# Image tokens through two attention layers, each followed by gated experts

A Trainium2 kernel in raw Bass, and a series of changes to it. Each change is traced through the code, then its result is given.

The kernel runs as a chain of phases, each opening its own semaphores and Block, and all but the last its own tiles: token building into H, a ReLU attention (b_), a softmax attention (c_), the layer-0 features and experts, a differential attention (e_), the layer-1 features and experts, and the output copy. Within a phase each engine in use runs its own instruction stream, most of them as Fori loops over 8 groups of 512 tokens, with two groups (STREAMS) in flight in several phases. The PE writes the eight PSUM banks of PS, DVE and ACT empty them, Pool does the -0.5 powers and some elementwise work, and SP moves data by DMA. Inside a phase, order comes from semaphores; in the loops their counts grow with the trip number, so a wait there names the n-th increment of its producer. phase_block clears a phase's semaphores on Pool after its Block has closed, and then runs an all-engine barrier.

## The inputs

The reference program's inputs, by name, type and shape:

~~~text
x: float32 [64, 1, 128, 128]
L0_tok_W: float32 [7, 64]
L0_tok_b: float32 [64]
L0_attn_Wq: float32 [64, 64]
L0_attn_Wk: float32 [64, 64]
L0_attn_Wv: float32 [64, 64]
L0_attn_Wo: float32 [64, 64]
L0_ffn_ln1_w: float32 [64]
L0_ffn_ln2_w: float32 [64]
L0_ffn_wq: float32 [64, 64]
L0_ffn_wk: float32 [32, 64]
L0_ffn_wv: float32 [32, 64]
L0_ffn_wo: float32 [64, 64]
L0_ffn_router_w: float32 [8, 64]
L0_ffn_w1: float32 [8, 170, 64]
L0_ffn_w2: float32 [8, 64, 170]
L0_ffn_w3: float32 [8, 170, 64]
L1_attn_Wq: float32 [64, 256]
L1_attn_Wkv: float32 [64, 512]
L1_attn_Wout: float32 [256, 64]
L1_attn_bout: float32 [64]
L1_attn_Wg: float32 [64, 256]
L1_attn_bg: float32 [256]
L1_attn_lq1: float32 [16]
L1_attn_lk1: float32 [16]
L1_attn_lq2: float32 [16]
L1_attn_lk2: float32 [16]
L1_attn_ln_gamma: float32 [32]
L1_attn_ln_beta: float32 [32]
L1_ffn_router_w: float32 [8, 64]
L1_ffn_w1: float32 [8, 682, 64]
L1_ffn_w2: float32 [8, 64, 682]
L1_ffn_w3: float32 [8, 682, 64]
~~~

## The kernel

This version passes the check below. Parts that the changes do not touch are left out, as marked.

~~~python
import math
import numpy as np
import concourse.bass as bass
from concourse import mybir
from contextlib import ExitStack
B = 64
IMG = 128
SIDE = 8
L = SIDE * SIDE
C = 64
P = 128
NTOK = B * L
NT = NTOK // P
GT = 4
NG = NT // GT
GTOK = GT * P
GB = GTOK // L
NF = 7
NOP = 4
NE = 8
HID0, HID1 = 170, 682
NH0, HD = 4, 16
NH1 = 8
DV = 32
LAMBDA_INIT = 0.8 - 0.6 * math.exp(-0.3)
LN_EPS, RMS_EPS = 1e-5, 1e-6
WSCALE = 64.0
STREAMS = 2
MAPS = [(0, 0), (1, 0), (0, 1), (1, 1), (3, 2), (2, 3), (3, 3)]
def constants():
# ... lines 31 to 63 left out
    add("cos_sin", np.concatenate([np.tile(np.cos(angle), (NH0, 1)), np.tile(np.sin(angle), (NH0, 1))]))
# ... lines 65 to 75 left out
    add("first", np.tile(np.arange(NE, 0, -1.0), (P, 1)))
    cols, at = {}, 0
    for name, a in parts.items():
        cols[name] = (at, at + a.shape[1])
        at += a.shape[1]
    return np.concatenate(list(parts.values()), 1).astype(np.float32), cols
def build(nc, d, out, cols):
    F32, F16 = mybir.dt.float32, mybir.dt.float16
    ALU, ACT, AX = mybir.AluOpType, mybir.ActivationFunctionType, mybir.AxisListType
    with ExitStack() as top:
        def tile(ctx, name, shape, dt=F32):
            return ctx.enter_context(nc.sbuf_tensor(name, shape, dt))
        phase_sems = []
        def sem(ctx, name):
            s = ctx.enter_context(nc.semaphore(name))
            if ctx is not top:
                phase_sems.append(s)
            return s
        def phase_block(ctx):
            def clear():
                for s in phase_sems:
                    nc.gpsimd.sem_clear(s)
                phase_sems.clear()
                nc.all_engine_barrier()
            ctx.callback(clear)
            return ctx.enter_context(nc.Block())
        def bc(ap, dims):
            return ap.unsqueeze(2).broadcast_to(list(ap.shape) + [dims])
        def over(ap, n):
            return ap.unsqueeze(1).broadcast_to([ap.shape[0], n, ap.shape[1]])
        PS = top.enter_context(nc.psum_tensor("PS", [P, 8, 512], F32))
        H = tile(top, "H", [P, NT, C])
        KC = tile(top, "KC", [P, sum(b - a for a, b in [cols[k] for k in cols])])
        def k(name, rows=P):
            a, b = cols[name]
            return KC[0:rows, a:b]
# ... lines 112 to 118 left out
        WQKV = tile(top, "WQKV", [C, 768])
        WG = tile(top, "WG", [C + 1, 256])
        WOUT = tile(top, "WOUT", [P, 2, C])
        RW = tile(top, "RW", [C, 2, NE])
        LNW = tile(top, "LNW", [C, 2])
        BTOK = tile(top, "BTOK", [P, C])
        BOUT = tile(top, "BOUT", [P, C])
        GAMMA = tile(top, "GAMMA", [P, DV])
        BETA = tile(top, "BETA", [P, DV])
        LAM = tile(top, "LAM", [P, 1])
        NHALF = tile(top, "NHALF", [P, NT * 8])
        consts_ok = sem(top, "consts_ok")
        with ExitStack() as ctx:
            IM = tile(ctx, "IM", [P, B, IMG])
            A1 = tile(ctx, "A1", [P, B, NOP * SIDE])
            A2 = tile(ctx, "A2", [NOP * SIDE, NOP, B * SIDE])
            WT = tile(ctx, "WT", [NF, C])
            WX = tile(ctx, "WX", [NOP * SIDE, NOP, C])
            WD = tile(ctx, "WD", [NOP * SIDE, NOP, SIDE, C])
            HT = tile(ctx, "HT", [P, NG // 2, SIDE * C])
            RAW = tile(ctx, "RAW", [C, 7, C])
            WKR = tile(ctx, "WKR", [32, C])
            WV0R = tile(ctx, "WV0R", [C, 32])
            VM = tile(ctx, "VM", [C, NH1])
            LQ = tile(ctx, "LQ", [P, 4, HD])
            LP = tile(ctx, "LP", [P, 2, HD])
            LS = tile(ctx, "LS", [P, 2])
            LE = tile(ctx, "LE", [P, 2])
            tok_dram = nc.dram_tensor("tok_scratch", (NTOK, C), F32, kind="Internal").ap()
            NIM = 8
            img_in = [sem(ctx, f"img_in{i}") for i in range(B // NIM)]
            consts_in, weights_in = sem(ctx, "consts_in"), sem(ctx, "weights_in")
            prep_mm, prep_done, w_step = sem(ctx, "prep_mm"), sem(ctx, "prep_done"), sem(ctx, "w_step")
            lam_exp = sem(ctx, "lam_exp")
            rows_mm, rows_copied = sem(ctx, "rows_mm"), sem(ctx, "rows_copied")
            cols_mm, cols_copied = sem(ctx, "cols_mm"), sem(ctx, "cols_copied")
            tok_mm, tok_ready, tok_out, tok_in = (sem(ctx, n) for n in ("tok_mm", "tok_ready", "tok_out", "tok_in"))
            wd_ready = sem(ctx, "wd_ready")
            NWL = 20
            block = phase_block(ctx)
            @block.sync
            def _(sp):
                sp.dma_start(KC[:], d["consts"]).then_inc(consts_in, 16)
                sp.dma_start(WT[:], d["L0_tok_W"]).then_inc(consts_in, 16)
                for i in range(B // NIM):
                    sp.dma_start(IM[:, i * NIM:(i + 1) * NIM, :],
                                 d["x"][i * NIM:(i + 1) * NIM].rearrange("b r c -> r b c")).then_inc(img_in[i], 16)
                tok_rows = tok_dram.rearrange("(t p x) c -> t p (x c)", p=P, x=SIDE)
                for t in range(NG // 2):
                    sp.wait_ge(tok_ready, t + 1)
                    sp.dma_start(tok_rows[t], HT[:, t, :]).then_inc(tok_out, 16)
                sp.wait_ge(tok_out, 16 * (NG // 2))
                sp.dma_start(H[:], tok_dram.rearrange("(t p) c -> p t c", p=P)).then_inc(tok_in, 16)
                sp.wait_ge(tok_in, 16)
            @block.scalar
            def _(act):
                for dst, name in ((RAW[:, 0, :], "L0_attn_Wq"), (RAW[:, 1, :], "L0_attn_Wk"), (RAW[:, 2, :], "L0_attn_Wv"),
                                  (RAW[:, 3, :], "L0_attn_WoT"), (RAW[:, 4, :], "L0_ffn_wq"), (WKR[:], "L0_ffn_wk"),
                                  (WV0R[:], "L0_ffn_wvT"), (WO0[:], "L0_ffn_woT"), (WQKV[:], "L1_qkv"), (WG[:], "L1_gate"),
                                  (WOUT[:], "L1_out"), (RW[:], "router"), (LNW[:], "ln_w"), (BTOK[:], "tok_b"),
                                  (BOUT[:], "bout"), (GAMMA[:], "gamma"), (BETA[:], "beta"), (LQ[:], "lam_q")):
                    act.dma_start(dst, d[name]).then_inc(weights_in, 16)
                act.wait_ge(w_step, 3)
                nc.scalar.activation(LE[:], LS[:], ACT.Exp).then_inc(lam_exp, 1)
                for i in range(B // 16):
                    act.wait_ge(rows_mm, i + 1)
                    nc.scalar.activation(A1[:, i * 16:(i + 1) * 16, :].rearrange("p b o -> p (b o)"),
                                         PS[:, i % 4, :], ACT.Copy).then_inc(rows_copied, 1)
                    act.wait_ge(cols_mm, i + 1)
                    nc.scalar.activation(A2[:, :, i * P:(i + 1) * P].rearrange("p o (b y) -> p b o y", b=16),
                                         PS[0:32, 4 + i % 2, :].rearrange("p (b o y) -> p b o y", o=NOP, y=SIDE),
                                         ACT.Copy).then_inc(cols_copied, 1)
# ... lines 191 to 225 left out
            def _(dve):
                dve.wait_ge(weights_in, 16 * 18)
                nc.vector.memset(NHALF[:], -0.5).then_inc(consts_ok, 1)
                nc.vector.tensor_tensor(LP[:], LQ[:, 0::2, :], LQ[:, 1::2, :], ALU.mult).then_inc(w_step, 1)
                dve.wait_ge(w_step, 1)
# ... lines 231 to 252 left out
                for t in range(NG // 2):
                    dve.wait_ge(tok_mm, t + 1)
                    nc.vector.tensor_tensor(HT[:, t, :].rearrange("p (x c) -> p x c", x=SIDE),
                                            PS[:, t, :].rearrange("p (x c) -> p x c", x=SIDE),
                                            over(BTOK[:], SIDE), ALU.add).then_inc(tok_ready, 1)
        X2 = tile(top, "X2", [P, NT, C])
        XS = tile(top, "XS", [P, NTOK], F16)
        LG = tile(top, "LG", [P, NT, NE])
        GATES = tile(top, "GATES", [P, NE, NT])
        def wait_apart(pe, what, n):
            n = pe.snap(pe.to_reg(n))
            pe.wait_ge(consts_ok, 1)
            pe.wait_ge(what, n)
        class Norm:
            def __init__(self, ctx, name):
                for f, shape in (("total", [GT]), ("cen", [GT, C]), ("sq", [GT, C]), ("ssq", [GT]), ("var", [GT]),
                                 ("rstd", [GT]), ("z", [GT, C])):
                    self.__dict__[f] = tile(ctx, f"{name}_{f}", [P, STREAMS] + shape)
                for f in ("total_ok", "cen_ok", "sq_ok", "ssq_ok", "var_ok", "rstd_ok", "z_ok"):
                    self.__dict__[f] = sem(ctx, f"{name}_{f}")
            def centre(self, dve, s, n, src):
                nc.vector.tensor_reduce(self.total[:, s], src, op=ALU.add, axis=AX.X).then_inc(self.total_ok, 1)
                dve.wait_ge(self.total_ok, n)
                nc.vector.scalar_tensor_tensor(out=self.cen[:, s], in0=bc(self.total[:, s], C), scalar=-1.0 / C,
                                               in1=src, op0=ALU.mult, op1=ALU.add).then_inc(self.cen_ok, 1)
            def square(self, act, s, n):
                act.wait_ge(self.cen_ok, n)
                nc.scalar.activation(self.sq[:, s], self.cen[:, s], ACT.Square).then_inc(self.sq_ok, 1)
            def variance(self, dve, s, n, eps):
                dve.wait_ge(self.sq_ok, n)
                nc.vector.tensor_reduce(self.ssq[:, s], self.sq[:, s], op=ALU.add, axis=AX.X).then_inc(self.ssq_ok, 1)
                dve.wait_ge(self.ssq_ok, n)
                nc.vector.tensor_scalar(self.var[:, s], self.ssq[:, s], 1.0 / C, eps, ALU.mult, ALU.add).then_inc(self.var_ok, 1)
            def power(self, pool, s, n):
                pool.wait_ge(self.var_ok, n)
                nc.gpsimd.tensor_tensor(self.rstd[:, s], self.var[:, s], NHALF[:, 0:GT], ALU.pow).then_inc(self.rstd_ok, 1)
            def scale(self, dve, s, n):
                dve.wait_ge(self.rstd_ok, n)
                nc.vector.tensor_tensor(self.z[:, s], self.cen[:, s], bc(self.rstd[:, s], C), ALU.mult).then_inc(self.z_ok, 1)
        def tiles(a, g):
            return a[:, bass.ds(g * GT, GT), :]
        with ExitStack() as ctx:
            ln = Norm(ctx, "b_ln")
            zT = tile(ctx, "b_zT", [C, STREAMS, GTOK])
            uT = tile(ctx, "b_uT", [C, STREAMS, GTOK])
            val = tile(ctx, "b_val", [P, STREAMS, GT, C])
            att = tile(ctx, "b_att", [P, STREAMS, GT, P])
            zT_mm, zT_ok, u_mm, u_ok, v_mm, v_ok, sc_mm, att_ok, ctx_mm, h_ok = (
                sem(ctx, "b_" + n) for n in ("zT_mm", "zT_ok", "u_mm", "u_ok", "v_mm", "v_ok", "sc_mm", "att_ok", "ctx_mm", "h_ok"))
            block = phase_block(ctx)
            @block.vector
            def _(dve):
                with dve.Fori(0, NG // STREAMS) as it:
                    ns = [it * STREAMS + s + 1 for s in range(STREAMS)]
                    hs = [tiles(H, it * STREAMS + s) for s in range(STREAMS)]
                    for s, n in enumerate(ns):
                        ln.centre(dve, s, n, hs[s])
                    for s, n in enumerate(ns):
                        ln.variance(dve, s, n, LN_EPS)
                    for s, n in enumerate(ns):
                        ln.scale(dve, s, n)
                    for s, n in enumerate(ns):
                        dve.wait_ge(v_mm, n)
                        nc.vector.tensor_copy(val[:, s], PS[:, 4 * s + 2, 0:GT * C].rearrange("p (t c) -> p t c", c=C)).then_inc(v_ok, 1)
                    for s, n in enumerate(ns):
                        dve.wait_ge(sc_mm, n)
                        nc.vector.scalar_tensor_tensor(
                            out=att[:, s], in0=PS[:, 4 * s + 3, :].rearrange("p (t l) -> p t l", l=P), scalar=0.0,
                            in1=over(k("lin_mask"), GT), op0=ALU.max, op1=ALU.mult).then_inc(att_ok, 1)
                    for s, n in enumerate(ns):
                        dve.wait_ge(ctx_mm, n)
                        nc.vector.tensor_tensor(hs[s], hs[s], PS[:, 4 * s, 0:GT * C].rearrange("p (t c) -> p t c", c=C),
                                                ALU.add).then_inc(h_ok, 1)
            @block.scalar
            def _(act):
                with act.Fori(0, NG // STREAMS) as it:
                    ns = [it * STREAMS + s + 1 for s in range(STREAMS)]
                    for s, n in enumerate(ns):
                        ln.square(act, s, n)
                    for s, n in enumerate(ns):
                        act.wait_ge(zT_mm, n)
                        nc.scalar.activation(zT[:, s], PS[0:C, 4 * s, :], ACT.Copy).then_inc(zT_ok, 1)
                    for s, n in enumerate(ns):
                        act.wait_ge(u_mm, n)
                        nc.scalar.activation(uT[:, s], PS[0:C, 4 * s + 1, :], ACT.Copy).then_inc(u_ok, 1)
            @block.gpsimd
            def _(pool):
                with pool.Fori(0, NG // STREAMS) as it:
                    for s in range(STREAMS):
                        ln.power(pool, s, it * STREAMS + s + 1)
            @block.tensor
            def _(pe):
                with pe.Fori(0, NG // STREAMS) as it:
                    ns = [it * STREAMS + s + 1 for s in range(STREAMS)]
                    for s, n in enumerate(ns):
                        wait_apart(pe, ln.z_ok, n)
                        for t in range(GT):
                            last = nc.tensor.transpose(PS[0:C, 4 * s, t * P:(t + 1) * P], ln.z[:, s, t, :], ident)
# ... lines 351 to 371 left out
        with ExitStack() as ctx:
# ... lines 373 to 387 left out
            yT = tile(ctx, "c_yT", [C, STREAMS, GTOK])
            names = ("vz_ok", "rq_ok", "rr_ok", "nz_ok", "nT_mm", "nT_ok", "q_mm", "k_mm", "v_mm", "q_ok", "k_ok", "kr_mm",
                     "kb_ok", "vb_ok", "sc_mm", "sm_ok", "mx_ok", "sub_ok", "exp_ok", "eT_mm", "eT_ok", "av_mm", "rs_ok", "y_ok",
                     "yT_mm", "yT_ok", "o_mm", "x2_ok", "h_ok", "init")
            (vz_ok, rq_ok, rr_ok, nz_ok, nT_mm, nT_ok, q_mm, k_mm, v_mm, q_ok, k_ok, kr_mm, kb_ok, vb_ok, sc_mm, sm_ok, mx_ok,
             sub_ok, exp_ok, eT_mm, eT_ok, av_mm, rs_ok, y_ok, yT_mm, yT_ok, o_mm, x2_ok, h_ok, init) = (sem(ctx, "c_" + n) for n in names)
            block = phase_block(ctx)
            def by_seq(ap):
                return ap.rearrange("p (b l) -> p b l", l=L)
            @block.vector
            def _(dve):
                with dve.Fori(0, NG // STREAMS) as it:
                    ns = [it * STREAMS + s + 1 for s in range(STREAMS)]
# ... lines 401 to 405 left out
                    for s, n in enumerate(ns):
# ... lines 407 to 409 left out
                        dve.wait_ge(vz_ok, 2 * n - 1)
                        nc.vector.tensor_tensor(vz[:, s], vz[:, s], ln.rstd[:, s], ALU.mult).then_inc(vz_ok, 1)
                        dve.wait_ge(vz_ok, 2 * n)
                        nc.vector.tensor_scalar(rq[:, s], vz[:, s], RMS_EPS, None, ALU.add).then_inc(rq_ok, 1)
                    for s, n in enumerate(ns):
                        dve.wait_ge(rr_ok, n)
                        nc.vector.tensor_tensor(nz[:, s], ln.z[:, s], bc(rr[:, s], C), ALU.mult).then_inc(nz_ok, 1)
                    for s, n in enumerate(ns):
                        for mm, dst, bank, ok in ((q_mm, q2, 1, q_ok), (k_mm, k2, 2, k_ok)):
# ... lines 419 to 427 left out
                    for s, n in enumerate(ns):
# ... lines 429 to 433 left out
                        dve.wait_ge(mx_ok, n)
                        nc.vector.tensor_tensor(sc[:, s], sc[:, s], bc(mx[:, s], L), ALU.subtract).then_inc(sub_ok, 1)
                    for s, n in enumerate(ns):
                        dve.wait_ge(av_mm, n)
# ... lines 438 to 440 left out
                        nc.vector.tensor_tensor(y[:, s].rearrange("p t (h e) -> p (t h) e", e=HD), av[:, :, 0:HD],
                                                bc(rs[:, s], HD), ALU.mult).then_inc(y_ok, 1)
                    for s, n in enumerate(ns):
                        dve.wait_ge(o_mm, n)
# ... lines 445 to 448 left out
                        h = tiles(H, gs[s])
                        nc.vector.tensor_tensor(h, h, x2, ALU.add).then_inc(h_ok, 1)
            @block.scalar
            def _(act):
                with act.Fori(0, NG // STREAMS) as it:
                    ns = [it * STREAMS + s + 1 for s in range(STREAMS)]
                    for s, n in enumerate(ns):
                        ln.square(act, s, n)
                    for s, n in enumerate(ns):
                        act.wait_ge(nT_mm, n)
                        nc.scalar.activation(nT[:, s], PS[0:C, 4 * s, :], ACT.Copy).then_inc(nT_ok, 1)
                    for s, n in enumerate(ns):
                        act.wait_ge(kr_mm, n)
                        for h in range(NH0):
                            last = nc.scalar.activation(kb[:, s, :, h, :], by_seq(PS[:, 4 * s + 3, :]), ACT.Copy,
                                                        scale=k("head_mask")[:, h:h + 1])
                        last.then_inc(kb_ok, 1)
                    for s, n in enumerate(ns):
                        act.wait_ge(sub_ok, n)
                        nc.scalar.activation(sc[:, s], sc[:, s], ACT.Exp).then_inc(exp_ok, 1)
                    for s, n in enumerate(ns):
                        act.wait_ge(eT_mm, n)
                        nc.scalar.activation(eT[:, s].rearrange("p t k l -> p (t k l)"),
                                             PS[:, 4 * s + 1:4 * s + 3, :].rearrange("p k n -> p (k n)"), ACT.Copy).then_inc(eT_ok, 1)
                    for s, n in enumerate(ns):
                        act.wait_ge(yT_mm, n)
                        nc.scalar.activation(yT[:, s], PS[0:C, 4 * s + 3, :], ACT.Copy).then_inc(yT_ok, 1)
            @block.gpsimd
            def _(pool):
                nc.gpsimd.memset(vb[:], 0.0).then_inc(init, 1)
                pool.wait_ge(init, 1)
                for h in range(2):
                    nc.gpsimd.memset(vb[h * L:(h + 1) * L, :, :, :, h, HD:HD + 1], 1.0).then_inc(init, 1)
                    pool.wait_ge(init, h + 2)
                with pool.Fori(0, NG // STREAMS) as it:
                    ns = [it * STREAMS + s + 1 for s in range(STREAMS)]
                    for s, n in enumerate(ns):
                        ln.power(pool, s, n)
                    for s, n in enumerate(ns):
                        pool.wait_ge(rq_ok, n)
                        nc.gpsimd.tensor_tensor(rr[:, s], rq[:, s], NHALF[:, 0:GT], ALU.pow).then_inc(rr_ok, 1)
            @block.tensor
            def _(pe):
                pe.wait_ge(init, 3)
                with pe.Fori(0, NG // STREAMS) as it:
                    ns = [it * STREAMS + s + 1 for s in range(STREAMS)]
                    for s, n in enumerate(ns):
                        wait_apart(pe, nz_ok, n)
                        for t in range(GT):
                            last = nc.tensor.transpose(PS[0:C, 4 * s, t * P:(t + 1) * P], nz[:, s, t, :], ident)
# ... lines 499 to 506 left out
                                                        WV0[:], start=True, stop=True)
                        last.then_inc(v_mm, 1)
                    for s, n in enumerate(ns):
                        pe.wait_ge(k_ok, n)
                        nc.tensor.matmul(PS[:, 4 * s + 3, :], k("fold"), k2[:, s], start=True, stop=True).then_inc(kr_mm, 1)
                    for s, n in enumerate(ns):
                        wait_apart(pe, q_ok, n)
                        pe.wait_ge(kb_ok, n)
                        for b in range(GB):
                            at = (b // 2) * NH0 * L
                            last = nc.tensor.matmul(PS[b % 2 * L:(b % 2 + 1) * L, 4 * s + 1 + at // 512, at % 512:at % 512 + NH0 * L],
                                                    q2[:, s, b * L:(b + 1) * L], kb[:, s, b].rearrange("p h l -> p (h l)"),
                                                    start=True, stop=True)
                        last.then_inc(sc_mm, 1)
# ... lines 521 to 549 left out
        def features(layer):
            src = X2 if layer == 0 else H
            with ExitStack() as ctx:
                nm = f"f{layer}"
                ln = Norm(ctx, nm + "_ln")
                fT = tile(ctx, nm + "_fT", [C, STREAMS, GTOK])
                fT_mm, fT_ok, hi_ok, lo_ok, lg_mm, lg_ok = (sem(ctx, f"{nm}_{n}") for n in ("fT_mm", "fT_ok", "hi_ok", "lo_ok", "lg_mm", "lg_ok"))
                block = phase_block(ctx)
                @block.vector
                def _(dve):
                    with dve.Fori(0, NG // STREAMS) as it:
                        ns = [it * STREAMS + s + 1 for s in range(STREAMS)]
                        gs = [it * STREAMS + s for s in range(STREAMS)]
                        for s, n in enumerate(ns):
                            if layer == 0:
                                nc.vector.tensor_copy(ln.cen[:, s], tiles(src, gs[s])).then_inc(ln.cen_ok, 1)
                            else:
                                ln.centre(dve, s, n, tiles(src, gs[s]))
                        for s, n in enumerate(ns):
                            ln.variance(dve, s, n, RMS_EPS if layer == 0 else LN_EPS)
                        for s, n in enumerate(ns):
                            ln.scale(dve, s, n)
                        for s, n in enumerate(ns):
                            dve.wait_ge(fT_ok, n)
                            dve.wait_ge(hi_ok, n)
                            at = bass.ds(gs[s] * GTOK, GTOK)
                            nc.vector.tensor_tensor(XS[C:P, at], fT[:, s], XS[0:C, at], ALU.subtract).then_inc(lo_ok, 1)
                        for s, n in enumerate(ns):
                            dve.wait_ge(lg_mm, n)
                            nc.vector.tensor_copy(tiles(LG, gs[s]), PS[:, 4 * s + 1, 0:GT * NE].rearrange("p (t e) -> p t e", e=NE)).then_inc(lg_ok, 1)
                @block.scalar
                def _(act):
                    with act.Fori(0, NG // STREAMS) as it:
                        ns = [it * STREAMS + s + 1 for s in range(STREAMS)]
                        for s, n in enumerate(ns):
                            ln.square(act, s, n)
                        for s, n in enumerate(ns):
                            act.wait_ge(fT_mm, n)
                            scale = LNW[:, 1:2] if layer == 0 else 1.0
                            nc.scalar.activation(fT[:, s], PS[0:C, 4 * s, :], ACT.Copy, scale=scale).then_inc(fT_ok, 1)
                            nc.scalar.activation(XS[0:C, bass.ds((it * STREAMS + s) * GTOK, GTOK)], PS[0:C, 4 * s, :], ACT.Copy,
                                                 scale=scale).then_inc(hi_ok, 1)
                @block.gpsimd
                def _(pool):
                    with pool.Fori(0, NG // STREAMS) as it:
                        for s in range(STREAMS):
                            ln.power(pool, s, it * STREAMS + s + 1)
                @block.tensor
                def _(pe):
                    with pe.Fori(0, NG // STREAMS) as it:
                        ns = [it * STREAMS + s + 1 for s in range(STREAMS)]
                        for s, n in enumerate(ns):
                            wait_apart(pe, ln.z_ok, n)
                            for t in range(GT):
                                last = nc.tensor.transpose(PS[0:C, 4 * s, t * P:(t + 1) * P], ln.z[:, s, t, :], ident)
                            last.then_inc(fT_mm, 1)
                        for s, n in enumerate(ns):
                            pe.wait_ge(fT_ok, n)
                            pe.wait_ge(hi_ok, n)
                            for t in range(GT):
                                last = nc.tensor.matmul(PS[:, 4 * s + 1, t * NE:(t + 1) * NE], fT[:, s, t * P:(t + 1) * P],
                                                        RW[:, layer, :], start=True, stop=True)
                            last.then_inc(lg_mm, 1)
        def experts(layer):
# ... lines 614 to 620 left out
            NU, LAG, HB = len(body), 2, 3
            YB, TB = 6, 7
            with ExitStack() as ctx:
                nm = f"x{layer}"
                stage = tile(ctx, nm + "_stage", [P, 2, wcols])
                whi = tile(ctx, nm + "_whi", [P, 2, wcols], F16)
                wlo = tile(ctx, nm + "_wlo", [P, 2, wcols], F16)
                w2 = tile(ctx, nm + "_w2", [P, 2, full + 1, C])
                sil = tile(ctx, nm + "_sil", [P, HB, GTOK])
                hid_t = tile(ctx, nm + "_hid", [P, HB, GTOK])
                yT = tile(ctx, nm + "_yT", [P, 2, GTOK])
                gy = tile(ctx, nm + "_gy", [P, 2, GT, C])
                rt = {n: tile(ctx, f"{nm}_{n}", [P, NT, NE]) for n in ("e", "p", "w", "one1", "p2", "one2")}
                rv = {n: tile(ctx, f"{nm}_{n}", [P, NT]) for n in ("mx", "sum", "m1", "m2", "wm", "den")}
                whi_ok, wlo_ok, up_mm, sil_ok, hid_ok, y_mm, yT_ok, yt_mm, gy_ok, h_ok, r_step, r_exp, scaled = (
                    sem(ctx, f"{nm}_{n}") for n in ("whi_ok", "wlo_ok", "up_mm", "sil_ok", "hid_ok", "y_mm", "yT_ok", "yt_mm",
                                                     "gy_ok", "h_ok", "r_step", "r_exp", "scaled"))
                w_in, w2_in = ([sem(ctx, f"{nm}_{n}{i}") for i in range(2)] for n in ("w_in", "w2_in"))
                block = phase_block(ctx)
                GP = NG // STREAMS
                @block.sync
                def _(sp):
                    w13, w2d = d[f"w13_{layer}"], d[f"w2_{layer}"]
                    for e in range(NE):
                        if e >= 2:
                            sp.wait_ge(wlo_ok, e - 1)
                        sp.dma_start(stage[:, e % 2, :], w13[e]).then_inc(w_in[e % 2], 16)
                        if e >= 2:
                            sp.wait_ge(gy_ok, NG * (e - 1))
                        sp.dma_start(w2[:, e % 2], w2d[e]).then_inc(w2_in[e % 2], 16)
                @block.gpsimd
                def _(pool):
                    for e in range(NE):
                        pool.wait_ge(whi_ok, e + 1)
                        nc.gpsimd.tensor_scalar(stage[:, e % 2], stage[:, e % 2], WSCALE, None, ALU.mult).then_inc(scaled, 1)
                        pool.wait_ge(scaled, e + 1)
                        nc.gpsimd.tensor_tensor(wlo[:, e % 2], stage[:, e % 2], whi[:, e % 2], ALU.subtract).then_inc(wlo_ok, 1)
                @block.scalar
                def _(act):
# ... lines 660 to 728 left out
                def _(dve):
# ... lines 730 to 740 left out
                    step(nc.vector.tensor_tensor(rt["p"][:], rt["e"][:], bc(rv["sum"][:], NE), ALU.mult))
                    def pick(prob, top, one):
                        step(nc.vector.tensor_reduce(rv[top][:], prob[:], op=ALU.max, axis=AX.X))
                        step(nc.vector.tensor_tensor(rt["w"][:], prob[:], bc(rv[top][:], NE), ALU.is_equal))
# ... lines 745 to 754 left out
                    step(nc.vector.tensor_scalar(rv["den"][:], rv["den"][:], 1.0 / WSCALE, None, ALU.mult))
                    step(nc.vector.tensor_tensor(GATES[:].rearrange("p e t -> p t e"), rt["p"][:], bc(rv["den"][:], NE), ALU.mult))
                    for e in range(NE):
                        with dve.Fori(0, GP) as it:
                            def gated(s):
                                i = it * STREAMS + s + e * NG
                                dve.wait_ge(yt_mm, i + 1)
                                gate = GATES[:, e, bass.ds((it * STREAMS + s) * GT, GT)]
                                nc.vector.tensor_tensor(gy[:, s], PS[:, TB, 0:GT * C].rearrange("p (t c) -> p t c", c=C), bc(gate, C),
                                                        ALU.mult).then_inc(gy_ok, 1)
                                dve.wait_ge(gy_ok, i + 1)
                                h = tiles(H, it * STREAMS + s)
                                nc.vector.tensor_tensor(h, h, gy[:, s], ALU.add).then_inc(h_ok, 1)
                            for u, (s, j, banks) in enumerate(body):
                                q = it * NU + e * GP * NU + u
                                dve.wait_ge(sil_ok, q + 1)
                                if j < full:
                                    nc.vector.tensor_tensor(hid_t[:, u % HB], sil[:, u % HB], PS[:, banks[1], :], ALU.mult).then_inc(hid_ok, 1)
                                else:
# ... lines 774 to 780 left out
        with ExitStack() as ctx:
            ln = Norm(ctx, "e_ln")
            HP = 2 * NH1
            BLK = 2 * L
# ... lines 785 to 799 left out
            ob = tile(ctx, "e_ob", [P, GT, C])
            names = ("init", "zT_mm", "zT_ok", "q_mm", "k_mm", "g_mm", "q_ok", "kb_ok", "tg_ok", "v_mm", "vb_ok", "sc_mm", "mx_ok",
                     "sub_ok", "exp_ok", "eT_mm", "eT_ok", "av_mm", "rs_ok", "lam_ok", "o2_ok", "o_ok", "osq_ok", "ov_ok", "var_ok",
                     "or_ok", "on_ok", "gam_ok", "bet_ok", "og_ok", "oT_mm", "oT_ok", "out_mm", "ob_ok", "h_ok")
            (init, zT_mm, zT_ok, q_mm, k_mm, g_mm, q_ok, kb_ok, tg_ok, v_mm, vb_ok, sc_mm, mx_ok, sub_ok, exp_ok, eT_mm, eT_ok,
             av_mm, rs_ok, lam_ok, o2_ok, o_ok, osq_ok, ov_ok, var_ok, or_ok, on_ok, gam_ok, bet_ok, og_ok, oT_mm, oT_ok, out_mm,
             ob_ok, h_ok) = (sem(ctx, "e_" + n) for n in names)
            block = phase_block(ctx)
            def sbank(t):
                return 2 * (t % 2)
            @block.vector
            def _(dve):
                with dve.Fori(0, NG) as it:
                    n = it + 1
                    ln.centre(dve, 0, n, tiles(H, it))
                    ln.variance(dve, 0, n, LN_EPS)
                    ln.scale(dve, 0, n)
                    def softmax(t):
                        m = it * GT + t + 1
                        s4 = PS[:, sbank(t):sbank(t) + 2, :].rearrange("p k (h l) -> p (k h) l", l=L)
                        dve.wait_ge(sc_mm, m)
                        nc.vector.tensor_reduce(mx[:, t % 2], s4, op=ALU.max, axis=AX.X).then_inc(mx_ok, 1)
                        dve.wait_ge(mx_ok, m)
                        nc.vector.tensor_tensor(sc[:, t % 2], s4, bc(mx[:, t % 2], L), ALU.subtract).then_inc(sub_ok, 1)
                    def combine(t):
                        m = it * GT + t + 1
                        dve.wait_ge(av_mm, m)
                        av = PS[:, 6:8, 0:4 * 2 * (DV + 1)].rearrange("p k (m e) -> p k m e", e=DV + 1)
                        nc.vector.reciprocal(rs[:].rearrange("p (k m) u -> p k (m u)", k=2), av[:, :, :, DV]).then_inc(rs_ok, 1)
                        dve.wait_ge(rs_ok, m)
                        nc.vector.tensor_scalar(rs[:, :, 1], rs[:, :, 1], LAM[:], None, ALU.mult).then_inc(lam_ok, 1)
                        dve.wait_ge(lam_ok, m)
                        if t >= 2:
                            dve.wait_ge(o_ok, it * GT + t - 1)
                        for kk in range(2):
                            last = nc.vector.tensor_tensor(
                                o2[:, t % 2, 4 * kk:4 * kk + 4].rearrange("p m u e -> p (m u) e"), av[:, kk, :, 0:DV],
                                bc(rs[:, 4 * kk:4 * kk + 4, :].rearrange("p m u -> p (m u)"), DV), ALU.mult)
                        last.then_inc(o2_ok, 1)
                    softmax(0)
                    for t in range(1, GT):
                        softmax(t)
                        combine(t - 1)
                    combine(GT - 1)
                    dve.wait_ge(osq_ok, n)
                    nc.vector.tensor_reduce(ov[:], osq[:].rearrange("p t m e -> p (t m) e"), op=ALU.add, axis=AX.X).then_inc(ov_ok, 1)
                    dve.wait_ge(ov_ok, n)
                    nc.vector.tensor_scalar(ov[:], ov[:], 1.0 / DV, LN_EPS, ALU.mult, ALU.add).then_inc(var_ok, 1)
                    dve.wait_ge(or_ok, n)
                    om = o[:].rearrange("p t m e -> p (t m) e")
                    nc.vector.tensor_tensor(om, om, bc(orr[:], DV), ALU.mult).then_inc(on_ok, 1)
                    dve.wait_ge(bet_ok, n)
                    nc.vector.scalar_tensor_tensor(out=tg[:], in0=tg[:], scalar=1.0, in1=o[:].rearrange("p t m e -> p t (m e)"),
                                                   op0=ALU.add, op1=ALU.mult).then_inc(og_ok, 1)
                    dve.wait_ge(out_mm, n)
                    nc.vector.tensor_tensor(ob[:], PS[:, 4, 0:GT * C].rearrange("p (t c) -> p t c", c=C), over(BOUT[:], GT),
                                            ALU.add).then_inc(ob_ok, 1)
                    dve.wait_ge(ob_ok, n)
                    h = tiles(H, it)
                    nc.vector.tensor_tensor(h, h, ob[:], ALU.add).then_inc(h_ok, 1)
                    dve.wait_ge(h_ok, n)
            @block.gpsimd
            def _(pool):
                nc.gpsimd.memset(vb[:], 0.0).then_inc(init, 1)
                pool.wait_ge(init, 1)
                nc.gpsimd.memset(zT[C:C + 1, :], 1.0).then_inc(init, 1)
                pool.wait_ge(init, 2)
                for u in range(2):
                    nc.gpsimd.memset(vb[u * L:(u + 1) * L, :, :, u, DV:DV + 1], 1.0).then_inc(init, 1)
                    pool.wait_ge(init, u + 3)
                with pool.Fori(0, NG) as it:
                    n = it + 1
                    ln.power(pool, 0, n)
                    for t in range(GT):
                        m = it * GT + t + 1
                        pool.wait_ge(o2_ok, m)
                        nc.gpsimd.tensor_tensor(o[:, t], o2[:, t % 2, :, 0, :], o2[:, t % 2, :, 1, :], ALU.add).then_inc(o_ok, 1)
                    pool.wait_ge(o_ok, GT * n)
                    nc.gpsimd.tensor_tensor(osq[:], o[:], o[:], ALU.mult).then_inc(osq_ok, 1)
                    pool.wait_ge(var_ok, n)
                    nc.gpsimd.tensor_tensor(orr[:], ov[:], NHALF[:, 0:GT * NH1], ALU.pow).then_inc(or_ok, 1)
                    pool.wait_ge(on_ok, n)
                    om = o[:].rearrange("p t m e -> p (t m) e")
                    nc.gpsimd.tensor_tensor(om, om, over(GAMMA[:], GT * NH1), ALU.mult).then_inc(gam_ok, 1)
                    pool.wait_ge(gam_ok, n)
                    nc.gpsimd.tensor_tensor(om, om, over(BETA[:], GT * NH1), ALU.add).then_inc(bet_ok, 1)
            @block.scalar
            def _(act):
                with act.Fori(0, NG) as it:
# ... lines 889 to 893 left out
                    nc.scalar.activation(qT[:].rearrange("p k n -> p (k n)"), PS[:, 0:2, :].rearrange("p k n -> p (k n)"), ACT.Copy,
                                         scale=HD ** -0.5).then_inc(q_ok, 1)
                    act.wait_ge(k_mm, n)
                    for hf in range(2):
                        for h in range(4):
                            last = nc.scalar.activation(kb[:, :, hf, h, :], PS[:, 2 + hf, :].rearrange("p (b l) -> p b l", l=L), ACT.Copy,
                                                        scale=k("head_mask")[:, h:h + 1])
                    last.then_inc(kb_ok, 1)
                    act.wait_ge(v_mm, n)
                    for kk in range(2):
# ... lines 904 to 921 left out
                    turned(GT - 1)
                    act.wait_ge(oT_mm, n)
                    nc.scalar.activation(oT[:].rearrange("p t k l -> p (t k l)"), PS[:, 0:2, :].rearrange("p k n -> p (k n)"),
                                         ACT.Copy).then_inc(oT_ok, 1)
            @block.tensor
            def _(pe):
                pe.wait_ge(init, 4)
                with pe.Fori(0, NG) as it:
                    n = it + 1
                    wait_apart(pe, ln.z_ok, n)
                    for t in range(GT):
                        last = nc.tensor.transpose(PS[0:C, 4, t * P:(t + 1) * P], ln.z[:, 0, t, :], ident)
                    last.then_inc(zT_mm, 1)
# ... lines 935 to 939 left out
                        last = nc.tensor.matmul(PS[:, col, :], WQKV[:, col * P:(col + 1) * P], zT[0:C, :], start=True, stop=True)
                    last.then_inc(k_mm, 1)
                    for t in range(GT):
                        last = nc.tensor.matmul(PS[:, 6 + t // 2, t % 2 * 256:(t % 2 + 1) * 256], zT[:, t * P:(t + 1) * P], WG[:],
                                                start=True, stop=True)
                    last.then_inc(g_mm, 1)
                    wait_apart(pe, q_ok, n)
                    pe.wait_ge(kb_ok, n)
                    for b in range(GB):
                        for u in range(2):
                            last = nc.tensor.matmul(PS[u * L:(u + 1) * L, b // 2, b % 2 * 256:(b % 2 + 1) * 256],
                                                    zT[0:C, b * L:(b + 1) * L], WQKV[:, 512:768], start=True, stop=True)
                    last.then_inc(v_mm, 1)
                    wait_apart(pe, vb_ok, n)
# ... lines 954 to 1000 left out
                                                    start=(hf == 0), stop=(hf == 1))
                    last.then_inc(out_mm, 1)
        features(1)
        experts(1)
        with ExitStack() as ctx:
            out_done = sem(ctx, "out_done")
            block = phase_block(ctx)
            @block.sync
            def _(sp):
                sp.dma_start(out.rearrange("(t p) c -> p t c", p=P), H[:]).then_inc(out_done, 16)
                sp.wait_ge(out_done, 16)
def kernel(**inputs):
    import numpy as _np
# ... lines 1014 to 1018 left out
    def rows(v):
        return _np.broadcast_to(v[None], (P,) + v.shape)
# ... lines 1021 to 1056 left out
    for name, v in host.items():
        v = _np.ascontiguousarray(v)
        arrays[f"in_{name}"] = v
        dram[name] = nc.dram_tensor(f"in_{name}", v.shape, _mybir.dt.from_np(v.dtype), kind="ExternalInput").ap()
    out = nc.dram_tensor("out", (NTOK, C), _mybir.dt.float32, kind="ExternalOutput").ap()
# ... lines 1062 to 1065 left out
~~~

## The check

Each version is built for the chip and then run in the instruction-level simulator with its race detector on. The run must end, and the outputs must be finite and agree with the reference within bounds. A version can fail by a data race (a PSUM bank conflict among them), a semaphore race, a deadlock, NaN or inf, wrong values, a read of memory that it has not written, or a refusal by the build. The simulator fills memory that was never written with NaN and refuses most reads of bytes that still belong to an earlier tile.

## Change 1, to the kernel above

~~~diff
--- before.py
+++ after.py
@@ -829,8 +829,6 @@
                         dve.wait_ge(rs_ok, m)
                         nc.vector.tensor_scalar(rs[:, :, 1], rs[:, :, 1], LAM[:], None, ALU.mult).then_inc(lam_ok, 1)
                         dve.wait_ge(lam_ok, m)
-                        if t >= 2:
-                            dve.wait_ge(o_ok, it * GT + t - 1)
                         for kk in range(2):
                             last = nc.vector.tensor_tensor(
                                 o2[:, t % 2, 4 * kk:4 * kk + 4].rearrange("p m u e -> p (m u) e"), av[:, kk, :, 0:DV],
@@ -1004,7 +1002,7 @@
         experts(1)
         with ExitStack() as ctx:
             out_done = sem(ctx, "out_done")
-            block = phase_block(ctx)
+            block = ctx.enter_context(nc.Block())
             @block.sync
             def _(sp):
                 sp.dma_start(out.rearrange("(t p) c -> p t c", p=P), H[:]).then_inc(out_done, 16)
~~~

The change removes from combine the wait on o_ok that preceded the write of o2 from the third tile on, and opens the output phase with a plain Block in place of phase_block. Two things are to be checked: whether Pool's add has read o2[:, t % 2] of tile t - 2 before combine overwrites it, and whether nothing after the output phase needs out_done cleared or the extra barrier.

`o2` has two slots, picked by `t % 2`, and DVE runs combine(0), combine(1), combine(2), combine(3) in that order. combine(2) writes `o2[:, 0]`, the slot that Pool's `nc.gpsimd.tensor_tensor(o[:, t], o2[:, t % 2, :, 0, :], ...)` reads for t = 0. That add signals only `o_ok`. In the first trip combine(2) is left with waits on `av_mm` at 3, from the PE (no printed PE or ACT line waits for `o_ok`), and on `rs_ok` and `lam_ok` at 3, both raised by DVE itself. The last Pool count that DVE has waited for is `rstd_ok`, in `ln.scale`, and Pool raises it ahead of its four adds. DVE waits for `osq_ok` only after combine(3), so that wait covers the next trip's tiles 0 and 1 and not tile 2 of this trip.

The output phase is the last in `build`. SP holds at `sp.wait_ge(out_done, 16)` and no later phase waits on a semaphore, so the plain Block there costs nothing.

The e_ phase breaks: DVE overwrites `o2[:, 0]` for tile 2 with nothing ordering it after Pool's read for tile 0.

Verdict: it fails with a data race.

Result: the version failed with a data race.

~~~text
RaceCondition: Single-core race (core 0)
WRITE(e_o2) without proper synchronization with prior op READ(e_o2) which is Pool instruction #66, but this WRITE is only synchronized with Pool instructions through #65.
Prior Instruction I-2987 :  PL TensorTensor wait:S[e_o2_ok]>=R[Pool_tmp_2984] out=[dt.float32@e_o_set:[[1024, 128], [1, 256]]] in=[dt.float32@e_o2_set:[[1024, 128], [64, 8], [1, 32]], dt.float32@e_o2_set+32:[[1024, 128], [64, 8], [1, 32]]] op=AluOpType.add  update:S[e_o_ok]++1
Current Instruction I-2939 : DVE TensorTensor wait:S[e_lam_ok]>=R[DVE_tmp_2915] out=[dt.float32@e_o2_set:[[1024, 128], [1, 256]]] in=[dt.float32@PS_set+3072:[[4096, 128], [33, 8], [1, 32]], dt.float32@e_rs_set:[[16, 128], [1, 8], [0, 32]]] op=AluOpType.mult 
~~~

## Change 2, to the kernel above

~~~diff
--- before.py
+++ after.py
@@ -85,20 +85,8 @@
     with ExitStack() as top:
         def tile(ctx, name, shape, dt=F32):
             return ctx.enter_context(nc.sbuf_tensor(name, shape, dt))
-        phase_sems = []
         def sem(ctx, name):
-            s = ctx.enter_context(nc.semaphore(name))
-            if ctx is not top:
-                phase_sems.append(s)
-            return s
-        def phase_block(ctx):
-            def clear():
-                for s in phase_sems:
-                    nc.gpsimd.sem_clear(s)
-                phase_sems.clear()
-                nc.all_engine_barrier()
-            ctx.callback(clear)
-            return ctx.enter_context(nc.Block())
+            return ctx.enter_context(nc.semaphore(name))
         def bc(ap, dims):
             return ap.unsqueeze(2).broadcast_to(list(ap.shape) + [dims])
         def over(ap, n):
@@ -155,7 +143,7 @@
             tok_mm, tok_ready, tok_out, tok_in = (sem(ctx, n) for n in ("tok_mm", "tok_ready", "tok_out", "tok_in"))
             wd_ready = sem(ctx, "wd_ready")
             NWL = 20
-            block = phase_block(ctx)
+            block = ctx.enter_context(nc.Block())
             @block.sync
             def _(sp):
                 sp.dma_start(KC[:], d["consts"]).then_inc(consts_in, 16)
@@ -299,7 +287,7 @@
             att = tile(ctx, "b_att", [P, STREAMS, GT, P])
             zT_mm, zT_ok, u_mm, u_ok, v_mm, v_ok, sc_mm, att_ok, ctx_mm, h_ok = (
                 sem(ctx, "b_" + n) for n in ("zT_mm", "zT_ok", "u_mm", "u_ok", "v_mm", "v_ok", "sc_mm", "att_ok", "ctx_mm", "h_ok"))
-            block = phase_block(ctx)
+            block = ctx.enter_context(nc.Block())
             @block.vector
             def _(dve):
                 with dve.Fori(0, NG // STREAMS) as it:
@@ -391,7 +379,7 @@
                      "yT_mm", "yT_ok", "o_mm", "x2_ok", "h_ok", "init")
             (vz_ok, rq_ok, rr_ok, nz_ok, nT_mm, nT_ok, q_mm, k_mm, v_mm, q_ok, k_ok, kr_mm, kb_ok, vb_ok, sc_mm, sm_ok, mx_ok,
              sub_ok, exp_ok, eT_mm, eT_ok, av_mm, rs_ok, y_ok, yT_mm, yT_ok, o_mm, x2_ok, h_ok, init) = (sem(ctx, "c_" + n) for n in names)
-            block = phase_block(ctx)
+            block = ctx.enter_context(nc.Block())
             def by_seq(ap):
                 return ap.rearrange("p (b l) -> p b l", l=L)
             @block.vector
@@ -554,7 +542,7 @@
                 ln = Norm(ctx, nm + "_ln")
                 fT = tile(ctx, nm + "_fT", [C, STREAMS, GTOK])
                 fT_mm, fT_ok, hi_ok, lo_ok, lg_mm, lg_ok = (sem(ctx, f"{nm}_{n}") for n in ("fT_mm", "fT_ok", "hi_ok", "lo_ok", "lg_mm", "lg_ok"))
-                block = phase_block(ctx)
+                block = ctx.enter_context(nc.Block())
                 @block.vector
                 def _(dve):
                     with dve.Fori(0, NG // STREAMS) as it:
@@ -629,14 +617,14 @@
                 sil = tile(ctx, nm + "_sil", [P, HB, GTOK])
                 hid_t = tile(ctx, nm + "_hid", [P, HB, GTOK])
                 yT = tile(ctx, nm + "_yT", [P, 2, GTOK])
-                gy = tile(ctx, nm + "_gy", [P, 2, GT, C])
+                gy = tile(ctx, nm + "_gy", [P, GT, C])
                 rt = {n: tile(ctx, f"{nm}_{n}", [P, NT, NE]) for n in ("e", "p", "w", "one1", "p2", "one2")}
                 rv = {n: tile(ctx, f"{nm}_{n}", [P, NT]) for n in ("mx", "sum", "m1", "m2", "wm", "den")}
                 whi_ok, wlo_ok, up_mm, sil_ok, hid_ok, y_mm, yT_ok, yt_mm, gy_ok, h_ok, r_step, r_exp, scaled = (
                     sem(ctx, f"{nm}_{n}") for n in ("whi_ok", "wlo_ok", "up_mm", "sil_ok", "hid_ok", "y_mm", "yT_ok", "yt_mm",
                                                      "gy_ok", "h_ok", "r_step", "r_exp", "scaled"))
                 w_in, w2_in = ([sem(ctx, f"{nm}_{n}{i}") for i in range(2)] for n in ("w_in", "w2_in"))
-                block = phase_block(ctx)
+                block = ctx.enter_context(nc.Block())
                 GP = NG // STREAMS
                 @block.sync
                 def _(sp):
@@ -760,11 +748,11 @@
                                 i = it * STREAMS + s + e * NG
                                 dve.wait_ge(yt_mm, i + 1)
                                 gate = GATES[:, e, bass.ds((it * STREAMS + s) * GT, GT)]
-                                nc.vector.tensor_tensor(gy[:, s], PS[:, TB, 0:GT * C].rearrange("p (t c) -> p t c", c=C), bc(gate, C),
+                                nc.vector.tensor_tensor(gy[:], PS[:, TB, 0:GT * C].rearrange("p (t c) -> p t c", c=C), bc(gate, C),
                                                         ALU.mult).then_inc(gy_ok, 1)
                                 dve.wait_ge(gy_ok, i + 1)
                                 h = tiles(H, it * STREAMS + s)
-                                nc.vector.tensor_tensor(h, h, gy[:, s], ALU.add).then_inc(h_ok, 1)
+                                nc.vector.tensor_tensor(h, h, gy[:], ALU.add).then_inc(h_ok, 1)
                             for u, (s, j, banks) in enumerate(body):
                                 q = it * NU + e * GP * NU + u
                                 dve.wait_ge(sil_ok, q + 1)
@@ -804,7 +792,7 @@
             (init, zT_mm, zT_ok, q_mm, k_mm, g_mm, q_ok, kb_ok, tg_ok, v_mm, vb_ok, sc_mm, mx_ok, sub_ok, exp_ok, eT_mm, eT_ok,
              av_mm, rs_ok, lam_ok, o2_ok, o_ok, osq_ok, ov_ok, var_ok, or_ok, on_ok, gam_ok, bet_ok, og_ok, oT_mm, oT_ok, out_mm,
              ob_ok, h_ok) = (sem(ctx, "e_" + n) for n in names)
-            block = phase_block(ctx)
+            block = ctx.enter_context(nc.Block())
             def sbank(t):
                 return 2 * (t % 2)
             @block.vector
@@ -829,8 +817,6 @@
                         dve.wait_ge(rs_ok, m)
                         nc.vector.tensor_scalar(rs[:, :, 1], rs[:, :, 1], LAM[:], None, ALU.mult).then_inc(lam_ok, 1)
                         dve.wait_ge(lam_ok, m)
-                        if t >= 2:
-                            dve.wait_ge(o_ok, it * GT + t - 1)
                         for kk in range(2):
                             last = nc.vector.tensor_tensor(
                                 o2[:, t % 2, 4 * kk:4 * kk + 4].rearrange("p m u e -> p (m u) e"), av[:, kk, :, 0:DV],
@@ -1004,7 +990,7 @@
         experts(1)
         with ExitStack() as ctx:
             out_done = sem(ctx, "out_done")
-            block = phase_block(ctx)
+            block = ctx.enter_context(nc.Block())
             @block.sync
             def _(sp):
                 sp.dma_start(out.rearrange("(t p) c -> p t c", p=P), H[:]).then_inc(out_done, 16)
~~~

The change drops phase_block and its semaphore clearing from every phase, gives gy one buffer in place of two, and removes combine's wait on o_ok. Two things are to be checked: whether every semaphore a phase allocates stands at zero when that phase first waits on it, and whether Pool's add has read o2[:, t % 2] of tile t - 2 before combine overwrites it.

`clear` reset the counts that a phase had left behind. A count left over can add no order, so the fault below stands even with every semaphore at zero.

combine(2) writes `o2[:, 0]`, which Pool's add for t = 0 reads, and the wait on `o_ok` is gone. That is a second fault, met later, because the layer-0 experts run before the e_ phase.

In `gated`, the product writes `gy[:]` and raises `gy_ok`; DVE waits for `gy_ok` at i + 1, then adds `gy[:]` into `h` and raises `h_ok`. The next call waits for `yt_mm`, the PE's count for the next group, and its product writes the same `gy[:]`. The `gy_ok` increment belongs to the product ahead of the add, and neither `gated` nor any other printed line of the experts waits for `h_ok`. With two slots, the next product went to the other one. The Trainium skill's VectorE page calls the DRAIN between two ops a start-to-start gap, not a data-visibility fence, so queue position does not supply the order. The product races with the add before it on `gy`.

Verdict: it fails with a data race.

Result: the version failed with a data race.

~~~text
RaceCondition: Single-core race (core 0)
WRITE(x0_gy) without proper synchronization with prior op READ(x0_gy) which is DVE instruction #322, but this WRITE is only synchronized with DVE instructions through #321.
Prior Instruction I-2181 : DVE TensorTensor out=[dt.float32@H_set:R[DVE_tmp_2186][[2048, 128], [1, 256]]] in=[dt.float32@H_set:R[DVE_tmp_2186][[2048, 128], [1, 256]], dt.float32@x0_gy_set:[[256, 128], [1, 256]]] op=AluOpType.add  update:S[x0_h_ok]++1
Current Instruction I-2191 : DVE TensorTensor out=[dt.float32@x0_gy_set:[[256, 128], [1, 256]]] in=[dt.float32@PS_set+3584:[[4096, 128], [1, 256]], dt.float32@GATES_set:R[DVE_tmp_2196][[256, 128], [1, 4], [0, 64]]] op=AluOpType.mult  update:S[x0_gy_ok]++1
~~~

## Change 3, to the kernel above

~~~diff
--- before.py
+++ after.py
@@ -925,7 +925,7 @@
                                          ACT.Copy).then_inc(oT_ok, 1)
             @block.tensor
             def _(pe):
-                pe.wait_ge(init, 4)
+                pe.wait_ge(init, 3)
                 with pe.Fori(0, NG) as it:
                     n = it + 1
                     wait_apart(pe, ln.z_ok, n)
@@ -943,8 +943,8 @@
                         last = nc.tensor.matmul(PS[:, 6 + t // 2, t % 2 * 256:(t % 2 + 1) * 256], zT[:, t * P:(t + 1) * P], WG[:],
                                                 start=True, stop=True)
                     last.then_inc(g_mm, 1)
-                    wait_apart(pe, q_ok, n)
-                    pe.wait_ge(kb_ok, n)
+                    pe.wait_ge(q_ok, n)
+                    wait_apart(pe, kb_ok, n)
                     for b in range(GB):
                         for u in range(2):
                             last = nc.tensor.matmul(PS[u * L:(u + 1) * L, b // 2, b % 2 * 256:(b % 2 + 1) * 256],
@@ -1004,7 +1004,7 @@
         experts(1)
         with ExitStack() as ctx:
             out_done = sem(ctx, "out_done")
-            block = phase_block(ctx)
+            block = ctx.enter_context(nc.Block())
             @block.sync
             def _(sp):
                 sp.dma_start(out.rearrange("(t p) c -> p t c", p=P), H[:]).then_inc(out_done, 16)
~~~

In the e_ phase the change lowers the PE's wait on init from 4 to 3 and moves wait_apart from q_ok to kb_ok; the output phase gets a plain Block. Two things are to be checked: whether Pool's last memset of vb is ordered before the PE's first read of vb, and whether q_ok and kb_ok both reach n before the value matmuls overwrite banks 0 to 3.

Pool raises `init` four times and waits after each: `vb` zeroed, the ones row of `zT`, then two memsets into `vb`, the last followed by `pool.wait_ge(init, 4)`. Only then does Pool enter its Fori and reach `ln.power`, which raises `rstd_ok`. DVE's `ln.scale` waits for `rstd_ok` and raises `z_ok`, and the PE's first transpose in its loop stands behind `wait_apart(pe, ln.z_ok, n)`. By the PSUM page of the Trainium skill, an increment attached to an engine instruction fires on completion. So `z_ok` at 1 already implies `init` at 4, and every PE read of `vb` follows the last memset although the PE itself asks for 3.

ACT empties banks 0 and 1 into `qT` and raises `q_ok`; it empties banks 2 and 3 into `kb` and raises `kb_ok` on the last of eight copies. The value matmuls write bank `b // 2`, with b from 0 to 7. Both waits still stand ahead of that loop with value n, and `consts_ok` has been at 1 since the first phase. Swapping them changes no condition.

The output phase is the last, and no phase after it needs `out_done` cleared.

Verdict: it passes the check.

Result: the version passed the check.
